# A change to a kernel

A Trainium2 kernel in raw Bass. Each change is traced through the code before it is run; then its result is given, and at the end why.

## The inputs

The reference program's inputs, by name, type and shape:

~~~text
x: float32 [8, 64, 64, 96]
L0_conv_in_proj_w: float32 [384, 96]
L0_conv_conv_w: float32 [192, 1, 3, 3]
L0_conv_conv_b: float32 [192]
L0_conv_x_proj_w: float32 [4, 38, 192]
L0_conv_dt_proj_w: float32 [4, 192, 6]
L0_conv_dt_proj_b: float32 [4, 192]
L0_conv_A_logs: float32 [768, 16]
L0_conv_Ds: float32 [768]
L0_conv_ln_g: float32 [192]
L0_conv_ln_b: float32 [192]
L0_conv_out_proj_w: float32 [96, 192]
L1_conv_W1: float32 [384, 96]
L1_conv_b1: float32 [384]
L1_conv_W2: float32 [96, 384]
L1_conv_b2: float32 [96]
L1_conv_coef: float32 [384, 3]
~~~

## The kernel

This version passes the check below. Parts that the changes do not touch are left out, as marked.

~~~python
from contextlib import ExitStack
import numpy as np
import concourse.bass as bass
from concourse import mybir
ALU = mybir.AluOpType
ACT = mybir.ActivationFunctionType
AX = mybir.AxisListType
F32 = mybir.dt.float32
F32R = mybir.dt.float32r
NB = 8
HW = 64
L = HW * HW
C = 96
ND = 192
NS = 16
NK = 4
NR = 6
HID = 384
PADW = HW + 2
TC = 1024
NCH = L // TC
NG = 4
NJ = 3
HC2 = C // 2
NU = 100
COLS = 5
PX = COLS * NU
NQ = NU // COLS
def namer(nc, ctx, prefix):
    def sem(name):
        return ctx.enter_context(nc.semaphore(f"{prefix}_{name}"))
    return sem
def split_product(e, o, w, x, first=True, last=True):
    for i, (p, q) in enumerate(((0, 0), (0, 1), (1, 0))):
        r = e.matmul(o, w[p], x[q], start=first and i == 0, stop=last and i == 2)
# ... lines 36 to 43 left out
def pre_phase(nc, ctx, T, S):
    sem = namer(nc, ctx, "pre")
# ... lines 46 to 56 left out
    ps = S["psum"]
# ... lines 58 to 91 left out
    def sync(e):
# ... lines 93 to 105 left out
        for b in range(NB):
            for q in range(4):
                e.wait_ge(job_out, conv_job(b, q, 1) + 1)
                store(conv_slot(b, q), "xa", b, 0, q)
                if 4 * b + q:
                    store_wide(*divmod(4 * b + q - 1, 4))
# ... lines 112 to 119 left out
    def tensor(e):
# ... lines 121 to 123 left out
        def bank(job):
            if job >= NBANK:
                e.wait_ge(job_out, job - NBANK + 1)
            return ps[job % NBANK][0:C, :]
        def project(b, job, col, h0):
            o = bank(job)
            split_product(e, o, [w[:, col:col + C] for w in wins],
                          [x[:, h0 + 1:h0 + 9, 1:HW + 1] for x in xp[b % 2]]).then_inc(job_done)
        def conv(b, job, h0):
            o = bank(job)
# ... lines 134 to 152 left out
    def vector(e):
        def stats(b):
# ... lines 155 to 162 left out
            e.scalar_tensor_tensor(mv[:, 1:2], mv[:, 0:1], mv[:, 0:1], mv[:, 1:2], ALU.mult, ALU.add).then_inc(stat_step)
# ... lines 164 to 166 left out
            e.scalar_tensor_tensor(mv[:, 4:5], mv[:, 2:3], mv[:, 2:3], mv[:, 3:4], ALU.mult, ALU.subtract).then_inc(stat_step)
            e.wait_ge(stat_rstd, b + 1)
            e.scalar_tensor_tensor(mv[:, 7:8], mv[:, 2:3], -1.0, mv[:, 6:7], ALU.mult, ALU.mult).then_inc(stat_step)
        def wide(b, q):
# ... lines 171 to 175 left out
            for t in range(9):
                v = xc[b % 2][:, q * 16 + t // 3:q * 16 + t // 3 + 16, t % 3:t % 3 + HW]
                if t == 0:
                    e.tensor_scalar(acc, v, cww[:, 0:1], None, ALU.mult).then_inc(tap_done)
                else:
                    e.wait_ge(tap_done, n + t)
                    e.scalar_tensor_tensor(acc, v, cww[:, t:t + 1], acc, ALU.mult, ALU.add).then_inc(tap_done)
# ... lines 183 to 187 left out
        for t in range(9):
            e.tensor_tensor(cwr[:, t, :], win[:, 0:C], cwr[:, t, :], ALU.mult).then_inc(weights_split)
# ... lines 190 to 200 left out
    def scalar(e):
# ... lines 202 to 218 left out
        for b in range(NB):
            for r in range(8):
# ... lines 221 to 224 left out
                e.copy(xc[b % 2][:, r * 8 + 1:r * 8 + 9, 1:HW + 1],
                       ps[job % NBANK][0:C, :].rearrange("p (h w) -> p h w", w=HW)).then_inc(job_out)
            for q in range(4):
# ... lines 228 to 234 left out
                if 4 * b + q:
                    wide_silu(*divmod(4 * b + q - 1, 4))
# ... lines 237 to 243 left out
                if q == 0 and b + 1 < NB:
                    rstd(b + 1)
                if q == 1 and b + 1 < NB:
                    normalise(b + 1)
        wide_silu(NB - 1, 3)
    def pool(e):
        for t in (xp[0][0], xp[0][1], xc[0], xp[1][0], xp[1][1], xc[1]):
            a = t[:].bitcast(F32) if t.dtype == F32R else t[:]
            for v in (a[:, 0, :], a[:, PADW - 1, :], a[:, 1:HW + 1, 0:1], a[:, 1:HW + 1, HW + 1:PADW]):
                e.memset(v, 0.0).then_inc(pads_set)
        e.wait_ge(pads_set, 24)
        for b in range(NB):
            v = xt[b % 2][:].rearrange("p (h w) -> p h w", w=HW)
            hi, lo = (t[:, 1:HW + 1, 1:HW + 1] for t in xp[b % 2])
            e.wait_ge(normed, b + 1)
            if b >= 2:
                e.wait_ge(job_done, NJOB * (b - 1))
            e.tensor_copy(hi, v).then_inc(hi_made)
            e.wait_ge(hi_made, b + 1)
            e.tensor_tensor(lo, v, hi, ALU.subtract).then_inc(split_made)
    run_block(nc, sync, tensor, vector, scalar, pool)
def scan_phase(nc, ctx, T, S):
    sem = namer(nc, ctx, "scan")
    NBLK = TC // 128
    GDIAG, GPOOL, GSCALE, GDIRECT = 2, 3, 1, 0
    CLOADS = ((2, 3), (0,), (1,))
    DIRECT, DIAGONAL, SCALED = 0, 1, 2
    ORDER = (2, 2, 2, 0, 3, 3, 3, 0, 1, 1, 1, 0)
    KIND = tuple(DIRECT if g == GDIRECT else SCALED if g == GSCALE else DIAGONAL for g in ORDER)
    ON = (GDIAG, GSCALE, GPOOL)
# ... lines 274 to 281 stand in the diff
    FILL_AHEAD = 2
    wx = T("wx", [C, NK, 2, 128])
    dtw = T("dtw", [C + NR, NK * ND], F32R)
    dtm = T("dtm", [C + NR, 2])
    dtb = T("dtb", [C, NK * 2])
    am = T("am", [128, NK * 2 * NJ * NG])
    selb = T("selb", [C, 128], F32R)
    selt = T("selt", [C, NDIAG], F32R)
    sely = T("sely", [128, 32])
    u = T("u", [C, 2, L])
    yt = T("yt", [C, TC])
    yp = T("yp", [C, TC])
    ds = T("ds", [C, 2, NK])
    dsum = T("dsum", [C, 2])
    idn = T("idn", [128, 128])
    dg = T("dg", [C, 2, C])
    dlr = T("dlr", [128, NSLOT, TC])
    dur = T("dur", [128, NDUR, TC])
    crep = T("crep", [128, NG, TC])
    NE, NH, NHC = 3, 4, 6
    E = T("E", [128, NE, TC])
    H = T("H", [128, NH, TC])
    HC = T("HC", [128, NHC, TC])
    dlt = T("dlt", [128, TC])
    dl, bc = (dlt[0:C, :], yt[:]), dlt[C:128, :]
    dlu = T("dlu", [C, TC])
    blt = T("blt", [128, NBLK * NDIAG])
    diag = T("diag", [128, 4, NBLK, 128])
    sdl = T("sdl", [128, NBLK, 2, NJ, 4, 32])
    diagp = T("diagp", [128, 4, NBLK, 128])
    dluT = T("dluT", [128, NBLK, 2, C])
    sx = T("sx", [C + NR, 2, TC], F32R)
    car = T("car", [128, 2 * NJ * NG])
    psum = S["psumall"]
    P = [psum[:, i * 1024:(i + 1) * 1024] for i in range(NP)]
    yps = psum[:, 3072:4096]
    selbf = crep[0:C, 0, 0:128]
    seltf = crep[0:C, 1, 0:NDIAG]
    dtwf = HC[0:C + NR, 0, 0:NK * ND]
    dtwt = HC[0:C + NR, 1, 0:NK * ND]
# ... lines 322 to 325 left out
    steps = [(b, k, ci, half) for b in range(NB) for k in KORDER[b % 2] for ci in range(NCH) for half in range(2)]
    NSTEP = len(steps)
    NCHUNK = NSTEP // 2
    NUNIT = 12 * NSTEP
    NACT = 4 * NBLK
    consts_in = sem("consts_in")
    a_made = sem("a_made")
    ve_set = sem("ve_set")
    dtw_made = sem("dtw_made")
    u_in = [[sem(f"u_in{h}{i}") for i in range(NCH)] for h in range(2)]
    x_done = sem("x_done")
    sx_copied = sem("sx_copied")
    sx_split = sem("sx_split")
    dt_done = sem("dt_done")
    dl_made = sem("dl_made")
    dlu_made = sem("dlu_made")
    lt_done = sem("lt_done")
    lt_copied = sem("lt_copied")
    bt_done = sem("bt_done")
    bt_copied = sem("bt_copied")
    diag_made = sem("diag_made")
    scaled = sem("scaled")
    dl_out = [sem(f"dl_out{i}") for i in range(2)]
    dlu_out = sem("dlu_out")
    bc_copied = sem("bc_copied")
    bc_out = sem("bc_out")
    dlr_in = [sem(f"dlr_in{i}") for i in range(NSLOT)]
    dur_in = [sem(f"dur_in{i}") for i in range(NDUR)]
    crep_in = [sem(f"crep_in{i}") for i in range(len(CLOADS))]
    fill_done = sem("fill_done")
    mul_done = sem("mul_done")
    pool_diag_made = sem("pool_diag_made")
# ... lines 358 to 363 stand in the diff
    y_stored = sem("y_stored")
    skip_made = sem("skip_made")
    yp_in = sem("yp_in")
    yp_added = sem("yp_added")
    def t_of(k, ci):
        return TC * (ci if k < 2 else NCH - 1 - ci)
    def view(k, h, t0, n):
        if k % 2 == 0:
            return u[:, h, t0:t0 + n]
        return u[:, h, :].rearrange("p (h w) -> p w h", w=HW)[:, t0 // HW:(t0 + n) // HW, :]
    def shaped(ap, k):
        return ap if k % 2 == 0 else ap.rearrange("p (w h) -> p w h", h=HW)
    def place(un):
        m, x = divmod(un, 12)
        return steps[m] + (m, ORDER[x], x % NJ)
    def kind(un):
        return KIND[un % 12]
    def muls(un):
        n, r = divmod(un, 12)
        return n * KIND.count(DIRECT) + KIND[:r].count(DIRECT)
    def last_of(m, **want):
# ... lines 385 to 390 stand in the diff
        return 64 * ((NJ * m + j) // NSLOT + 1)
    def before(m, j):
        i = NJ * m + j - NSLOT
        return divmod(i, NJ) if i >= 0 else None
    def dur_slot(m, j):
        return (NJ * m + j) % NDUR
    def dur_loaded(m, j):
        return 64 * ((NJ * m + j) // NDUR + 1)
    def load_of(g):
        return next(i for i, groups in enumerate(CLOADS) if g in groups)
    def cell(un):
        b, k, ci, half, m, g, j = place(un)
        return (half * NJ + j) * NG + g
    def has_carry(un):
        return 0 <= un < NUNIT and place(un)[2] < NCH - 1
    def carries(un):
        m, x = divmod(un, 12)
        line, rest = divmod(m, 2 * NCH)
        return 6 * (line * (2 * NCH - 2) + min(rest, 2 * NCH - 2)) + (x // 2 + 1 if rest < 2 * NCH - 2 else 0)
    def second(m):
        return m % (NK * 2 * NCH) >= 4 * NCH
    def seconds(m):
        line, rest = divmod(m, NK * 2 * NCH)
        return line * 4 * NCH + max(0, rest - 4 * NCH)
    def rows_wait(e, m):
        b, k, ci, _ = steps[m]
        if k == KORDER[b % 2][0]:
            for h in range(2):
                e.wait_ge(u_in[h][t_of(k, ci) // TC], 16 * (b + 1))
    def side_jobs(n, x):
        c = n // 2 + 1
        jobs = []
        if n % 2 == 0:
            if x == 4 and c < NCHUNK:
                jobs += [("x", c)]
            if x == 6 and c < NCHUNK:
                jobs += [("dt", 2 * c)]
            if x == 8 and c < NCHUNK:
                jobs += [("dt", 2 * c + 1)]
            if x == 10 and c < NCHUNK:
                jobs += [("bt", c)]
        elif c < NCHUNK:
            if x == 1:
                jobs += [("lt", 2 * c)]
            if x == 6:
                jobs += [("lt", 2 * c + 1)]
        return jobs
    ring = [("x", 0), ("dt", 0), ("bt", 0), ("lt", 0), ("dt", 1), ("lt", 1)] + [("unit", un) for un in range(FILL_AHEAD)]
    for un in range(NUNIT):
        if un + FILL_AHEAD < NUNIT:
            ring += [("unit", un + FILL_AHEAD)]
        ring += side_jobs(*divmod(un, 12))
    place_of = {job: i for i, job in enumerate(ring)}
    released = {"unit": scan_done, "x": sx_split, "dt": dl_made, "bt": bt_copied, "lt": lt_copied}
    def bank(*job):
# ... lines 446 to 453 stand in the diff
        def load_rows(b, ci, half):
            t0 = t_of(KORDER[b % 2][0], ci)
            e.dma_start(u[:, half, t0:t0 + TC], S["xa"][b, half, :, t0:t0 + TC]).then_inc(u_in[half][t0 // TC], 16)
        def next_rows(m, half):
            b, k, ci, _ = steps[m]
            if k == KORDER[b % 2][-1] and b + 1 < NB:
                e.wait_ge(y_copied, m + 1)
                load_rows(b + 1, ci, half)
        def out_dlu(m):
            if m >= 2:
                for j in range(NJ):
                    e.wait_ge(dur_in[dur_slot(m - 2, j)], dur_loaded(m - 2, j))
            e.wait_ge(dlu_made, m + 1)
            e.dma_start(S["dlu"][m % 2], dlu[:]).then_inc(dlu_out, 16)
        def in_dur(m, j):
            e.wait_ge(dlu_out, 16 * (m + 1))
            if NJ * m + j >= NDUR:
                mb, jb = divmod(NJ * m + j - NDUR, NJ)
                e.wait_ge(mul_done, muls(last_of(mb, j=jb, kinds=(DIRECT,))) + 1)
            i = dur_slot(m, j)
            for q in range(4):
                e.dma_start(dur[32 * q:32 * q + 32, i, :], S["dlu"][m % 2][32 * j:32 * j + 32, :]).then_inc(dur_in[i], 16)
        def in_dlr(m, j):
            e.wait_ge(dl_out[m % 2], 16 * (m // 2 + 1))
            if before(m, j):
                mb, jb = before(m, j)
                e.wait_ge(exp_done, last_of(mb, j=jb) + 1)
            i = slot(m, j)
            for q in range(4):
                e.dma_start(dlr[32 * q:32 * q + 32, i, :], S["dl"][m % 4][32 * j:32 * j + 32, :]).then_inc(dlr_in[i], 16)
        def in_crep(c, i):
# ... lines 485 to 491 stand in the diff
                            S["bc"][c % 2, 4 * g0 + q:4 * (g0 + n - 1) + q + 1:4, :].partition_broadcast(32)).then_inc(crep_in[i], 16)
        def load_y(m):
            if m == NSTEP or not second(m):
                return
            b, k, ci, half = steps[m]
            t0 = t_of(k, ci)
            e.wait_ge(y_stored, 16 * (steps.index((b, (k + 2) % NK, NCH - 1 - ci, half)) + 1))
            if seconds(m):
                e.wait_ge(yp_added, seconds(m))
            e.dma_start(yp[:], S["yk"][b, k % 2, half, :, t0:t0 + TC]).then_inc(yp_in, 16)
        for ci in range(NCH):
            load_rows(0, ci, 0)
            load_rows(0, ci, 1)
        for i in range(len(CLOADS)):
            in_crep(0, i)
        out_dlu(0)
        for j in range(NJ):
            in_dlr(0, j)
            if j < NDUR:
                in_dur(0, j)
        out_dlu(1)
        for n in range(NSTEP):
            c = n // 2 + 1
            more = n + 1 < NSTEP
            if more:
                in_dlr(n + 1, 0)
            if n % 2 == 0 and n:
                in_crep(c - 1, 1)
                in_crep(c - 1, 2)
            in_dur(n, 2)
            if n % 2 and n + 2 < NSTEP:
# ... lines 523 to 531 left out
            if n % 2 and c < NCHUNK:
                in_crep(c, 0)
            if n % 2 == 0 and n + 2 < NSTEP:
# ... lines 535 to 537 left out
        e.wait_ge(y_stored, 16 * NSTEP)
    def tensor(e):
        def project(c, sub):
            b, k, ci, _ = steps[2 * c]
            t0 = t_of(k, ci) + sub * 512
# ... lines 543 to 545 left out
            o = bank("x", c)[:, sub * 512:(sub + 1) * 512]
# ... lines 547 to 555 left out
        def delta(m):
            b, k, ci, half = steps[m]
            bank_free(e, "dt", m)
            e.wait_ge(sx_split, m // 2 + 1)
            for sub in range(2):
                r = e.matmul(bank("dt", m)[0:C, sub * 512:(sub + 1) * 512], dtw[:, k * ND + half * C:k * ND + (half + 1) * C],
                             sx[:, m // 2 % 2, sub * 512:(sub + 1) * 512], start=True, stop=True)
            r.then_inc(dt_done)
        def spread(o, c):
            for sub in range(2):
                r = e.matmul(o[:, sub * 512:(sub + 1) * 512], selb[:], sx[0:C, c % 2, sub * 512:(sub + 1) * 512],
                             start=True, stop=True)
            return r
        def turn_b(c):
            o = bank("bt", c)
            bank_free(e, "bt", c)
            e.wait_ge(sx_split, c + 1)
            for k in range(NBLK):
                r = e.matmul(o[:, NDIAG * k:NDIAG * (k + 1)], sx[0:C, c % 2, k * 128:(k + 1) * 128], selt[:], start=True, stop=True)
            r.then_inc(bt_done)
        def turn(m):
            o = bank("lt", m)
            bank_free(e, "lt", m)
            e.wait_ge(dlu_made, m + 1)
            for k in range(NBLK):
                at = k // 4 * 512 + k % 4 * C
                r = e.transpose(o[:, at:at + C], dlu[:, k * 128:(k + 1) * 128], idn[0:C, 0:C])
            r.then_inc(lt_done)
        def fill(un):
            if un >= NUNIT:
                return
            b, k, ci, half, m, g, j = place(un)
            bank_free(e, "unit", un)
            if kind(un) == DIRECT:
                e.wait_ge(sx_split, m // 2 + 1)
                spread(bank("unit", un), m // 2).then_inc(fill_done)
            elif kind(un) == SCALED:
                e.wait_ge(scaled, NACT * (m // 2 + 1))
                for i in range(NBLK):
                    r = e.transpose(bank("unit", un)[:, i * 128:(i + 1) * 128],
                                    sdl[:, i, m % 2, j, :, :].rearrange("p q d -> p (q d)"), idn[:])
                r.then_inc(fill_done)
            else:
                e.wait_ge(lt_copied, m + 1)
                if g == GPOOL:
                    e.wait_ge(pool_diag_made, PARTS * (m // 2 + 1))
                else:
                    e.wait_ge(diag_made, NACT * (m // 2 + 1))
                for i in range(NBLK):
                    for q in range(4):
                        r = e.matmul(bank("unit", un)[32 * q:32 * q + 32, i * 128:(i + 1) * 128],
                                     dluT[:, i, m % 2, 32 * j:32 * j + 32], diagp[:, q, i, :] if g == GPOOL else diag[:, q, i, :],
                                     start=True, stop=True)
                r.then_inc(fill_done)
        def sum_y(i, sub):
            m, g = divmod(i, NG)
            b, k, ci, half = steps[m]
            cols = slice(sub * 512, (sub + 1) * 512)
            if sub == 0 and g == 0 and m:
                e.wait_ge(y_copied, m)
            if g == 0 and second(m):
                e.wait_ge(yp_in, 16 * (seconds(m) + 1))
                r = e.matmul(yps[0:C, cols], idn[0:C, 0:C], yp[:, cols], start=True, stop=False)
                if sub:
                    r.then_inc(yp_added)
            if g == 0 and k == 0:
                t0 = t_of(k, ci) + sub * 512
# ... lines 623 to 629 stand in the diff
            if sub:
                r.then_inc(y_summed)
        e.wait_ge(consts_in, NCONST)
        e.wait_ge(ve_set, 2)
        e.wait_ge(dtw_made, 4)
        def side_job(name, n):
            if name == "x":
                project(n, 0)
                project(n, 1)
            elif name == "dt":
                delta(n)
            elif name == "bt":
                turn_b(n)
            else:
                turn(n)
        side_job("x", 0)
        side_job("dt", 0)
        side_job("bt", 0)
        side_job("lt", 0)
        side_job("dt", 1)
        side_job("lt", 1)
        for un in range(FILL_AHEAD):
            fill(un)
        for un in range(NUNIT + 12):
            n, x = divmod(un, 12)
            fill(un + FILL_AHEAD)
            if un >= 5 and (un - 5) % 3 < 2 and (un - 5) // 3 < NG * NSTEP:
                sum_y((un - 5) // 3, (un - 5) % 3)
            if n == NSTEP:
                continue
            for job in side_jobs(n, x):
                side_job(*job)
    def vector(e):
        def split(c):
            e.wait_ge(sx_copied, c + 1)
            e.tensor_tensor(sx[64:C + NR, c % 2, :], bank("x", c)[64:C + NR, :], sx[64:C + NR, c % 2, :], ALU.subtract).then_inc(sx_split)
        def multiply(un):
            m, j = un // 12, un % 3
            e.wait_ge(fill_done, un + 1)
            e.wait_ge(dur_in[dur_slot(m, j)], dur_loaded(m, j))
            e.tensor_tensor(bank("unit", un), dur[:, dur_slot(m, j), :], bank("unit", un), ALU.mult).then_inc(mul_done)
        def scan(un):
            b, k, ci, half, m, g, j = place(un)
            cc = cell(un)
            init = 0.0 if ci == 0 else car[:, cc:cc + 1]
            decay, drive = E[:, un % NE, :], bank("unit", un)
            if kind(un) == DIRECT:
                e.wait_ge(mul_done, muls(un) + 1)
# ... lines 678 to 692 stand in the diff
        e.tensor_copy(dtw[:], dtwf).then_inc(dtw_made)
        e.wait_ge(dtw_made, 1)
        e.tensor_tensor(dtwt, dtwf, dtw[:], ALU.subtract).then_inc(dtw_made)
        e.wait_ge(dtw_made, 2)
        e.tensor_scalar(dtwt, dtwt, dtm[:, 1:2], None, ALU.mult).then_inc(dtw_made)
        e.wait_ge(dtw_made, 3)
        e.scalar_tensor_tensor(dtw[:], dtw[:], dtm[:, 0:1], dtwt, ALU.mult, ALU.add).then_inc(dtw_made)
        e.tensor_reduce(dsum[:], ds[:], AX.X, ALU.add).then_inc(skip_made)
        e.wait_ge(skip_made, 1)
        for half in range(2):
            e.tensor_scalar(dg[:, half, :], idn[0:C, 0:C], dsum[:, half:half + 1], None, ALU.mult).then_inc(skip_made)
        split(0)
        for un in range(NUNIT):
            n, x = divmod(un, 12)
            c = n // 2 + 1
# ... lines 708 to 713 stand in the diff
        def project(c):
# ... lines 715 to 724 stand in the diff
            e.wait_ge(dt_done, m + 1)
            if m >= 2:
                e.wait_ge(dl_out[m % 2], 16 * (m // 2))
                e.wait_ge(dlu_made, m - 1)
            if m % 2 and m > 3:
                e.wait_ge(y_stored, 16 * (m - 3))
            e.activation(dl[m % 2], bank("dt", m)[0:C, :], ACT.Softplus, bias=dtb[:, kk:kk + 1]).then_inc(dl_made)
        def turn_b(c):
            e.wait_ge(bt_done, c + 1)
            if c:
                e.wait_ge(diag_made, NACT * c)
                e.wait_ge(scaled, NACT * c)
                e.wait_ge(pool_diag_made, PARTS * c)
            e.copy(blt[:].rearrange("p (n k) -> p k n", k=NBLK),
                   bank("bt", c)[:, 0:NBLK * NDIAG].rearrange("p (k n) -> p k n", n=NDIAG)).then_inc(bt_copied)
        def turn(m):
            o = bank("lt", m)
            e.wait_ge(lt_done, m + 1)
            if m >= 2:
                e.wait_ge(fill_done, last_of(m - 2, kinds=(DIAGONAL,)) + 1)
                e.wait_ge(scaled, NACT * (m // 2))
            e.copy(dluT[:, :, m % 2, :].rearrange("p (s k) c -> p s k c", s=2),
                   o.rearrange("p (s x) -> p s x", s=2)[:, :, 0:NBLK // 2 * C].rearrange("p s (k c) -> p s k c", c=C)).then_inc(lt_copied)
        def diagonal(c, i):
            if i == 0:
                e.wait_ge(bt_copied, c + 1)
                if c:
                    e.wait_ge(fill_done, last_of(2 * c - 1, g=GDIAG) + 1)
            q, blk = divmod(i, NBLK)
            n = 4 * NBLK * ON.index(GDIAG) + i
            e.mul(diag[:, q, blk, :], idn[:], blt[:, n:n + 1]).then_inc(diag_made)
        def scale(c, i):
            if i == 0:
                e.wait_ge(bt_copied, c + 1)
                e.wait_ge(lt_copied, 2 * c + 2)
                if c:
                    e.wait_ge(fill_done, last_of(2 * c - 1, g=GSCALE) + 1)
            q, blk = divmod(i, NBLK)
            n = 4 * NBLK * ON.index(GSCALE) + i
            e.mul(sdl[:, blk, :, :, q, :].rearrange("p h j d -> p (h j) d"),
                  dluT[:, blk, :, :].rearrange("p h (j d) -> p (h j) d", d=32), blt[:, n:n + 1]).then_inc(scaled)
        def weights(c, first, n):
            for i in range(first, first + n):
                if i < NACT:
                    diagonal(c, i)
                else:
                    scale(c, i - NACT)
        def exp(un):
            if un >= NUNIT:
                return
            b, k, ci, half, m, g, j = place(un)
            ae = ((k * 2 + half) * NJ + j) * NG + g
            e.wait_ge(dlr_in[slot(m, j)], loaded(m, j))
            if un >= NE:
                e.wait_ge(scan_done, un - NE + 1)
# ... lines 780 to 789 stand in the diff
                e.wait_ge(y_stored, 16 * m)
            if m % 2 == 0:
                e.wait_ge(dl_out[1], 16 * min(m // 2 + 2, NSTEP // 2))
                e.wait_ge(dlu_made, min(m + 4, NSTEP))
            e.copy(yt[:], yps[0:C, :]).then_inc(y_copied)
        def out_dl(m):
            if m >= 4:
                for j in range(NJ):
                    e.wait_ge(dlr_in[slot(m - 4, j)], loaded(m - 4, j))
            e.wait_ge(dl_made, m + 1)
            e.dma_start(S["dl"][m % 4], dl[m % 2]).then_inc(dl_out[m % 2], 16)
        def out_bc(c):
            if c >= 2:
                for i in range(len(CLOADS)):
                    e.wait_ge(crep_in[i], 64 * (c - 1))
            e.wait_ge(bc_copied, c + 1)
            e.dma_start(S["bc"][c % 2], bc[NR:NR + NS, :]).then_inc(bc_out, 16)
        def store_y(m):
            b, k, ci, half = steps[m]
            t0 = t_of(k, ci)
            e.wait_ge(y_copied, m + 1)
            e.dma_start(S["yk"][b, k % 2, half, :, t0:t0 + TC], yt[:]).then_inc(y_stored, 16)
        e.preload_act_table_set("exp_and_others")
        e.wait_ge(consts_in, NCONST)
        e.activation(am[:], am[:], ACT.Exp).then_inc(a_made)
        e.wait_ge(a_made, 1)
        e.mul(am[:], am[:], -1.0).then_inc(a_made)
        e.wait_ge(ve_set, 1)
        project(0)
        out_bc(0)
        delta(0)
        out_dl(0)
        turn_b(0)
        turn(0)
        delta(1)
        out_dl(1)
        turn(1)
        e.wait_ge(a_made, 2)
        made = sum(DIAGS[:24 - DIAG_AT])
        weights(0, 0, NACT)
        exp(0)
        exp(1)
        weights(0, NACT, made - NACT)
        for un in range(NUNIT + 12):
            n, x = divmod(un, 12)
            c = n // 2 + 1
            exp(un + 2)
            if n < NSTEP and n % 2 == 0 and c < NCHUNK:
                if x == 6:
                    out_bc(c)
                if x == 9:
                    out_dl(2 * c)
                if x == 11:
                    out_dl(2 * c + 1)
            if x == 6 and n:
                store_y(n - 1)
            if un % 2 == 0 and has_carry(un - 1):
                carry(un - 1)
            if x == 5 and n:
                copy_y(n - 1)
            if n == NSTEP:
                continue
            if n % 2 == 0:
                if x == 5 and c < NCHUNK:
                    project(c)
                if x == 8 and c < NCHUNK:
                    delta(2 * c)
                if x == 10 and c < NCHUNK:
                    delta(2 * c + 1)
                if x == 11 and c < NCHUNK:
                    turn_b(c)
            elif c < NCHUNK:
                if x == 4:
                    turn(2 * c)
                if x == 8:
                    turn(2 * c + 1)
            y = (12 * n + x - DIAG_AT) % 24
            d = c if 12 * (n % 2) + x >= DIAG_AT else c - 1
            if d < NCHUNK:
                weights(d, sum(DIAGS[:y]), DIAGS[y])
    def pool(e):
        def delta(m):
            b, k, ci, half = steps[m]
            e.wait_ge(dl_made, m + 1)
            if m:
                e.wait_ge(dlu_out, 16 * m)
                e.wait_ge(lt_done, m)
            rows_wait(e, m)
            e.tensor_tensor(shaped(dlu[:], k), shaped(dl[m % 2], k), view(k, half, t_of(k, ci), TC), ALU.mult).then_inc(dlu_made)
        def diagonal(c, part):
            n = 4 // PARTS
            lo = NBLK * (4 * ON.index(GPOOL) + part * n)
            e.wait_ge(bt_copied, c + 1)
            if c:
                e.wait_ge(fill_done, last_of(2 * c - 1, g=GPOOL) + 1)
            e.affine_select(diagp[:, part * n:(part + 1) * n, :, :].rearrange("p q k t -> p (q k) t"),
                            blt[:, lo:lo + n * NBLK].unsqueeze(2).to_broadcast([128, n * NBLK, 128]),
                            pattern=[[0, n * NBLK], [1, 128]], compare_op=ALU.is_equal, fill=0.0, base=0,
                            channel_multiplier=-1).then_inc(pool_diag_made)
        def weigh(un):
            b, k, ci, half, m, g, j = place(un)
            e.wait_ge(scan_done, un + 1)
# ... lines 892 to 898 stand in the diff
            diagonal(0, part)
# ... lines 900 to 911 stand in the diff
                    delta(n + 2)
                if x in POOL_AT and c < NCHUNK:
                    diagonal(c, POOL_AT.index(x))
    run_block(nc, sync, tensor, vector, scalar, pool)
def post_phase(nc, ctx, T, S):
    sem = namer(nc, ctx, "post")
    jm = T("jm", [C, C])
    lng = T("lng", [C, 2])
    lnb = T("lnb", [C, 2])
    eps = T("eps2", [128, 1])
    wo = T("wo", [C, 2, C])
    w1t = T("w1t", [128, HID])
    b1 = T("b1", [128, 3])
    w2s = T("w2s", [128, 3, C])
    co = T("co", [128, 3, 3])
    b2 = T("b2", [1, C])
    crb = T("crb", [128, C])
    ut = T("ut", [128, NU])
    uth = T("uth", [128, NU])
    dn = T("dn", [NU, 64])
    g2 = T("g2", [128, 128])
    one = T("one", [128, 128])
    y = T("y", [128, 2, L])
    HH = HW // 2
    x1 = T("x1", [128, 2, C, HH])
    t1 = T("t1", [128, 64 * NU])
    t2 = T("t2", [NU, C, NU])
    NTERM = 4
    tmp = T("tmp", [C, NTERM, 1024])
# ... lines 941 to 954 left out
    ps = S["psum"]
# ... lines 956 to 1051 left out
    def bank(key):
        return banks[key][0]
# ... lines 1054 to 1145 left out
    def tensor(e):
# ... lines 1147 to 1157 left out
        def gather(b):
# ... lines 1159 to 1161 left out
            for t in range(NLN):
# ... lines 1163 to 1172 left out
                if t >= FIRST:
# ... lines 1174 to 1176 left out
                    for w in range(4):
                        for h in range(2):
                            for at in (0, 64):
                                r = e.matmul(o[at:at + 64, w * C:(w + 1) * C], yv[:, h, 8 * n + 2 * w + at // 64, :], wo[:, h, :],
# ... lines 1181 to 1205 left out
        def up(b, n):
# ... lines 1207 to 1209 left out
            for i in range(4):
                for at, c in ((0, 0), (64, HC2)):
                    for w in (0, 64):
                        p = at + w // 2
# ... lines 1214 to 1222 left out
        def down_h(b, n):
            o = take(e, ("down_h", b, n))
            e.wait_ge(main_ac, count(("down_w", b, n)))
            for at in (0, 64):
                r = e.matmul(o[at:at + 64, 0:8 * HH], dn[:], t2[:, 8 * n:8 * n + 8, at // 64:HW:2], start=True, stop=True)
            r.then_inc(down_h_done)
        def wide(b, t):
# ... lines 1230 to 1234 left out
            for i in range(COLS):
                for at in (0, 64):
                    r = e.matmul(o[at:at + 64, i * NU:(i + 1) * NU], t1v[at:at + 64, :, COLS * t + i], uth[at:at + 64, :],
# ... lines 1238 to 1273 left out
    def vector(e):
# ... lines 1275 to 1278 left out
        e.tensor_tensor(cr[:], bank(("cr",))[0:1, 0:C], b2[:], ALU.add).then_inc(side_ve)
        e.wait_ge(cr_spread, 1)
        e.tensor_copy(crb[:], bank(("crb",))[:, 0:C]).then_inc(side_ve)
        def gather(b):
# ... lines 1283 to 1295 left out
            for t in range(NLN):
                if 4 <= t < 12:
                    q = t - 4
                    e.wait_ge(rstd_made, 8 * b + q + 1)
                    for h in range(2):
                        v = y[0:C, h, q * 512:(q + 1) * 512]
                        r = e.tensor_tensor(v, v, rs[:, q % 2, :], ALU.mult)
                    r.then_inc(scaled)
                if 1 <= t < 9:
                    q = t - 1
                    e.wait_ge(meaned, 8 * b + q + 1)
                    for h in range(2):
                        v = y[0:C, h, q * 512:(q + 1) * 512]
                        r = e.tensor_tensor(v, v, bank(("mean", b, q))[0:C, :], ALU.subtract)
                    r.then_inc(side_ve)
                if t >= FIRST:
# ... lines 1312 to 1316 left out
                    e.tensor_tensor(v, v, bank(("project", b, n))[:, 0:4 * C].rearrange("p (w c) -> p c w", c=C),
# ... lines 1318 to 1324 left out
            for c0, at in ((0, 0), (HC2, 64)):
                e.tensor_reduce(s12[:, 0, at:at + HC2], xb(b)[:, c0:c0 + HC2, :], AX.X,
# ... lines 1327 to 1329 left out
            for c0, at in ((0, 0), (HC2, 64)):
                e.tensor_reduce(s12[:, 1, at:at + HC2], xsq[:, c0:c0 + HC2, :], AX.X,
# ... lines 1332 to 1337 left out
            e.tensor_copy(cm[:, 0:2], bank(("stat", b, 0))[:, 0:2]).then_inc(side_ve)
            yield
            o = bank(("stat", b, 1))
# ... lines 1341 to 1343 left out
            e.scalar_tensor_tensor(cm[:, 4:5], o[:, 0:1], cm[:, 2:3], cm[:, 3:4], ALU.mult, ALU.subtract).then_inc(side_ve)
# ... lines 1345 to 1349 left out
            e.tensor_tensor(w1s[1][:, p, :], bank(("stat", b, 2))[:, 0:HID], w1s[0][:, p, :], ALU.subtract).then_inc(side_ve)
# ... lines 1351 to 1353 left out
            e.tensor_tensor(b1p[:, p, :], b1[:], bank(("stat", b, 3))[:, 0:3], ALU.subtract).then_inc(side_ve)
            yield
        def up(b, n):
# ... lines 1357 to 1359 left out
            e.tensor_copy(t1[:, n * 4 * NU:(n + 1) * 4 * NU], bank(("up", b, n))[:, 0:4 * NU]).then_inc(main_ve)
        def down_h(b, n):
# ... lines 1362 to 1365 left out
            e.tensor_tensor(xc, xc, bank(("down_h", b, n))[:, 0:8 * HH].rearrange("p (c h) -> p c h", h=HH), ALU.add).then_inc(main_ve)
        def wide(b, t):
            e.wait_ge(hi_made, NQ * b + t + 1)
            e.tensor_tensor(xu[1][:, t % 2, :], bank(("wide", b, t))[:, 0:PX], xu[0][:, t % 2, :], ALU.subtract).then_inc(main_ve)
        def hidden(b, q):
            for i in range(3):
                v = hs[:, q % 2, i, :]
                e.wait_ge(lin_made, 3 * NQ * b + 3 * q + i + 1)
                e.scalar_tensor_tensor(v, bank(("hidden", b, q, i))[:, 0:PX], b1p[:, b % 2, i:i + 1], v, ALU.add,
                                       ALU.mult).then_inc(main_ve)
        def back(b, q):
# ... lines 1377 to 1379 left out
            e.tensor_copy(t2[:, :, COLS * q:COLS * (q + 1)],
                          bank(("back", b, q))[0:NU, 0:COLS * C].rearrange("p (h c) -> p c h", c=C)).then_inc(main_ve)
# ... lines 1382 to 1397 left out
    def scalar(e):
# ... lines 1399 to 1401 left out
        def gather(b):
            for _ in range(IDLE + NT):
                yield
            for t in range(NLN):
# ... lines 1406 to 1412 left out
                if 3 <= t < 11:
# ... lines 1414 to 1418 left out
                    e.activation(v, bank(("var", b, q))[0:C, :], ACT.Ln, bias=eps[0:C, :]).then_inc(side_ac)
# ... lines 1420 to 1448 left out
            e.copy(w1s[0][:, b % 2, :], o[:, 0:HID]).then_inc(w1_hi)
# ... lines 1450 to 1456 left out
        def up(b, n):
# ... lines 1458 to 1460 left out
            e.copy(t1[:, n * 4 * NU:(n + 1) * 4 * NU], bank(("up", b, n))[:, 0:4 * NU]).then_inc(main_ac)
        def down_w(b, n):
            e.wait_ge(down_w_done, 12 * b + n + 1)
            e.copy(t2[:, 8 * n:8 * n + 8, 0:HW],
                   bank(("down_w", b, n))[0:NU, :].rearrange("p (c h) -> p c h", h=HW)).then_inc(main_ac)
        def wide(b, t):
# ... lines 1467 to 1469 left out
            e.copy(xu[0][:, t % 2, :], bank(("wide", b, t))[:, 0:PX]).then_inc(hi_made)
        def hidden(b, q):
            for i in range(3):
# ... lines 1473 to 1476 left out
                e.activation(hs[:, q % 2, i, :], bank(("hidden", b, q, i))[:, 0:PX], ACT.Identity, bias=b1a[:, b % 2, i:i + 1],
# ... lines 1478 to 1492 left out
    def pool(e):
# ... lines 1494 to 1501 left out
        def gather(b):
# ... lines 1503 to 1518 left out
            for t in range(NLN):
                if 5 <= t < 13:
# ... lines 1521 to 1524 left out
                    for h in range(2):
                        v = y[0:C, h, q * 512:(q + 1) * 512]
                        r = e.tensor_tensor(v, v, sz[:, q % 2, h, :], ALU.mult)
# ... lines 1528 to 1567 left out
def build_program(nc, S):
    with ExitStack() as top:
        psum = top.enter_context(nc.psum_tensor("psum", [128, 4096], F32))
        S["psumall"] = psum
        S["psum"] = [psum[:, i * 512:(i + 1) * 512] for i in range(8)]
        for name, shape in (("xa", [NB, 2, C, L]), ("sz", [NB, 2, C, L]), ("yk", [NB, 2, 2, C, L]),
                            ("dl", [4, C, TC]), ("dlu", [2, C, TC]), ("bc", [2, NS, TC])):
            S[name] = nc.dram_tensor(f"scr_{name}", shape, F32, kind="Internal").ap()
        for phase in (pre_phase, scan_phase, post_phase):
            with ExitStack() as ctx:
                def T(n, shape, dt=F32):
                    return ctx.enter_context(nc.sbuf_tensor(n, shape, dt))
# ... lines 1580 to 1584 left out
def constants():
# ... lines 1586 to 1597 left out
    dtm = np.zeros((C + NR, 2), f)
# ... lines 1599 to 1606 left out
    up = (1 + waves.sum(2)) / HW
    waves[:, :, -1] /= 2
    dn = (1 + waves.sum(2)).T / NU
# ... lines 1610 to 1614 left out
def lay_out(i):
# ... lines 1616 to 1624 left out
    wx[:, C:C + NR] = xp[:, 0:6]
    wx[:, C + NR:C + NR + NS] = xp[:, NR + NS:]
    wx[:, C + NR + NS:C + NR + NS + 4] = xp[:, NR + 8:NR + 12]
    dt = k["L0_conv_dt_proj_w"].transpose(2, 0, 1).reshape(NR, NK * ND)
    dtw = np.zeros((C + NR, NK * ND), np.float32)
# ... lines 1630 to 1654 left out
def kernel(**inputs):
    import concourse.bacc as _bacc
    from concourse.bass_utils import run_bass_kernel_spmd as _run
# ... lines 1658 to 1660 left out
    arrays, S = {}, {}
    for name, a in data.items():
        arrays[f"in_{name}"] = a
        S[name] = nc.dram_tensor(f"in_{name}", a.shape, mybir.dt.from_np(a.dtype), kind="ExternalInput").ap()
    S["out"] = nc.dram_tensor("out_0_dram", (NB, 128, C * HW // 2), F32, kind="ExternalOutput").ap()
# ... lines 1666 to 1668 left out
~~~

## The check

Each version is built for the chip and then run in the instruction-level simulator with its race detector on. The run must end, and the outputs must be finite and agree with the reference within bounds. A version can fail by a data race, a semaphore race, a deadlock, NaN or inf, wrong values, a read of memory that it has not written, or a refusal by the build. The simulator fills memory that was never written with NaN and refuses most reads of bytes that still belong to an earlier tile.

## Change 1, to the kernel above

~~~diff
--- before.py
+++ after.py
@@ -274,8 +274,9 @@
     NDIAG = 4 * len(ON)
     DIAGS = (3, 5, 3, 3, 5, 5, 3, 5, 4, 5, 5, 5, 5, 4, 4, 0, 0, 0, 0, 0, 0, 0, 0, 0)
     DIAG_AT = 14
+    OWN = tuple(n % 2 == 1 and x in (8, 9) for n in range(2) for x in range(12))
     PARTS = 2
-    POOL_AT = (7, 9)
+    POOL_AT = (8, 9)
     NSLOT = 4
     NDUR = 2
     NP = 3
@@ -358,6 +359,7 @@
     exp_done = sem("exp_done")
     scan_done = sem("scan_done")
     hc_done = sem("hc_done")
+    own_hc_done = sem("own_hc_done")
     carried = sem("carried")
     y_summed = sem("y_summed")
     y_copied = sem("y_copied")
@@ -385,6 +387,15 @@
         return max(un for un in range(12 * m, 12 * m + 12)
                    if want.get("g", place(un)[5]) == place(un)[5] and want.get("j", un % 3) == un % 3
                    and kind(un) in want.get("kinds", (DIRECT, DIAGONAL, SCALED)))
+    def own(un):
+        return OWN[un % 24]
+    def owns(un):
+        return un // 24 * sum(OWN) + sum(OWN[:un % 24])
+    def others(un):
+        return un - owns(un)
+    in_H = [un for un in range(NUNIT) if not own(un)]
+    def ends(t, a, b):
+        return t[:, a:b + 1:b - a] if b > a else t[:, a:b - 1 if b else None:b - a]
     def slot(m, j):
         return (NJ * m + j) % NSLOT
     def loaded(m, j):
@@ -446,8 +457,17 @@
         return P[place_of[job] % NP]
     def bank_free(e, *job):
         i = place_of[job] - NP
-        if i >= 0:
-            e.wait_ge(released[ring[i][0]], ring[i][1] + 1)
+        if i < 0:
+            return
+        name, n = ring[i]
+        if name == "unit" and own(n):
+            e.wait_ge(own_hc_done, owns(n + 1))
+            if has_carry(n):
+                e.wait_ge(carried, carries(n))
+        else:
+            e.wait_ge(released[name], n + 1)
+            if name == "x":
+                e.wait_ge(bc_copied, n + 1)
     def sync(e):
         for t, n in consts:
             e.dma_start(t, S[n]).then_inc(consts_in, 16)
@@ -485,7 +505,9 @@
             e.wait_ge(bc_out, 16 * (c + 1))
             groups = CLOADS[i]
             if c:
-                e.wait_ge(hc_done, max(last_of(2 * c - 1, g=g) for g in groups) + 1)
+                last = max(last_of(2 * c - 1, g=g) for g in groups)
+                e.wait_ge(hc_done, others(last + 1))
+                e.wait_ge(own_hc_done, owns(last + 1))
             g0, n = groups[0], len(groups)
             for q in range(4):
                 e.dma_start(crep[32 * q:32 * q + 32, g0:g0 + n, :],
@@ -623,7 +645,9 @@
                 e.wait_ge(skip_made, 3)
                 e.matmul(yps[0:C, cols], dg[:, half, :], u[:, half, t0:t0 + 512], start=not second(m), stop=False)
             if sub == 0:
-                e.wait_ge(hc_done, 3 * (i + 1))
+                e.wait_ge(hc_done, others(3 * (i + 1)))
+                if owns(3 * (i + 1)) > owns(3 * i):
+                    e.wait_ge(own_hc_done, owns(3 * (i + 1)))
             for j in range(NJ):
                 r = e.matmul(yps[32 * j:32 * j + 32, cols], sely[:], HC[:, (3 * i + j) % NHC, cols],
                              start=g == 0 and k != 0 and not second(m), stop=g == NG - 1)
@@ -678,15 +702,25 @@
             else:
                 e.wait_ge(fill_done, un + 1)
             e.wait_ge(exp_done, un + 1)
-            if un >= NH:
-                e.wait_ge(hc_done, un - NH + 1)
-            if has_carry(un - NH):
-                e.wait_ge(carried, carries(un - NH))
+            out, at = H[:, others(un) % NH, :], others(un) - NH
+            if own(un):
+                out = drive
+            elif at >= 0:
+                e.wait_ge(hc_done, at + 1)
+                if has_carry(in_H[at]):
+                    e.wait_ge(carried, carries(in_H[at]))
             if ci:
                 e.wait_ge(carried, carries(un - 24))
             step = 1 if k < 2 else -1
-            e.tensor_tensor_scan(H[:, un % NH, ::step], decay[:, ::step], drive[:, ::step], init,
+            e.tensor_tensor_scan(out[:, ::step], decay[:, ::step], drive[:, ::step], init,
                                  ALU.mult, ALU.add).then_inc(scan_done)
+        def weigh(un):
+            b, k, ci, half, m, g, j = place(un)
+            e.wait_ge(scan_done, un + 1)
+            e.wait_ge(crep_in[load_of(g)], 64 * (m // 2 + 1))
+            if un >= NHC:
+                e.wait_ge(y_summed, (un - NHC) // 3 + 1)
+            e.tensor_tensor(HC[:, un % NHC, :], bank("unit", un), crep[:, g, :], ALU.mult).then_inc(own_hc_done)
         e.wait_ge(consts_in, NCONST)
         e.tensor_copy(selt[:], seltf).then_inc(ve_set)
         e.tensor_copy(selb[:], selbf).then_inc(ve_set)
@@ -708,6 +742,8 @@
             if kind(un) == DIRECT:
                 multiply(un)
             scan(un)
+            if own(un):
+                weigh(un)
             if c < NCHUNK and n % 2 == 0 and x == 6:
                 split(c)
     def scalar(e):
@@ -715,10 +751,10 @@
             e.wait_ge(x_done, c + 1)
             if c >= 2:
                 e.wait_ge(fill_done, 24 * (c - 1))
+            e.copy(sx[:, c % 2, :], bank("x", c)[0:C + NR, :]).then_inc(sx_copied)
             if c:
                 e.wait_ge(bc_out, 16 * c)
             e.copy(bc, bank("x", c)[C:128, :]).then_inc(bc_copied)
-            e.copy(sx[:, c % 2, :], bank("x", c)[0:C + NR, :]).then_inc(sx_copied)
         def delta(m):
             b, k, ci, half = steps[m]
             kk = k * 2 + half
@@ -780,10 +816,12 @@
             e.activation(E[:, un % NE, :], dlr[:, slot(m, j), :], ACT.Exp, scale=am[:, ae:ae + 1]).then_inc(exp_done)
         def carry(un):
             last = TC - 1 if place(un)[1] < 2 else 0
-            c0, c1 = cell(un - 1), cell(un)
-            cells = car[:, c0:c1 + 1:c1 - c0] if c1 > c0 else car[:, c0:c1 - 1 if c1 else None:c1 - c0]
             e.wait_ge(scan_done, un + 1)
-            e.copy(cells, H[:, (un - 1) % NH:un % NH + 1, last]).then_inc(carried)
+            ends_in = H[:, :, last], others(un - 1) % NH, others(un) % NH
+            if own(un):
+                at = [place_of["unit", v] % NP for v in (un - 1, un)]
+                ends_in = psum[:, last:NP * TC:TC], at[0], at[1]
+            e.copy(ends(car, cell(un - 1), cell(un)), ends(*ends_in)).then_inc(carried)
         def copy_y(m):
             e.wait_ge(y_summed, NG * (m + 1))
             if m:
@@ -892,7 +930,7 @@
             e.wait_ge(crep_in[load_of(g)], 64 * (m // 2 + 1))
             if un >= NHC:
                 e.wait_ge(y_summed, (un - NHC) // 3 + 1)
-            e.tensor_tensor(HC[:, un % NHC, :], H[:, un % NH, :], crep[:, g, :], ALU.mult).then_inc(hc_done)
+            e.tensor_tensor(HC[:, un % NHC, :], H[:, others(un) % NH, :], crep[:, g, :], ALU.mult).then_inc(hc_done)
         delta(0)
         delta(1)
         for part in range(PARTS):
@@ -900,12 +938,12 @@
         for un in range(NUNIT + 1):
             n, x = divmod(un, 12)
             c = n // 2 + 1
-            if un:
+            if un and not own(un - 1):
                 weigh(un - 1)
             if n == NSTEP:
                 break
             if n % 2 == 0:
-                if x == 8 and n + 2 < NSTEP:
+                if x == 9 and n + 2 < NSTEP:
                     delta(n + 2)
             else:
                 if x == 2 and n + 2 < NSTEP:
~~~

### Trace

1. The hunks, in order.
- `OWN` marks positions 20 and 21 of every 24 units; `POOL_AT` goes from (7, 9) to (8, 9).
- New semaphore `own_hc_done`.
- New helpers `own`, `owns`, `others`, `in_H`, `ends`.
- `bank_free`: a bank last held by an own unit waits on `own_hc_done` and `carried`; after an "x" job also on `bc_copied`.
- `in_crep` and `sum_y` wait on `hc_done` through `others` and on `own_hc_done` through `owns`.
- `scan`: the `H` slot is `others(un) % NH`; own units scan in place into their PSUM bank; new Vector `weigh` reads the bank and `crep`, writes `HC`.
- Scalar `project`: the `sx` copy moves before the `bc` copy.
- `carry`: the source goes through `ends`, from `psum` for own units.
- Pool: `weigh` reindexed and skipped for own units; even-step `delta` moves from x == 8 to x == 9.

2. Counts. `owns`(20, 21, 22, 24, 45) = 0, 1, 2, 2, 3. `others`(19, 20, 21, 22, 23, 24) = 19, 20, 20, 20, 21, 22. `in_H` = 0..19, 22, 23, 24, ... Unit 20 has x = 8, g = `ORDER[8]` = 1, SCALED, j = 2; unit 21 has g = 1, j = 0. Neither is DIRECT, so `multiply` does not touch them. NSTEP = 8·4·4·2 = 256, NUNIT = 3072.

3. Does an `H` slot get overwritten early? Unit 22 writes slot 20 % 4 = 0, `at` = 16, waits `hc_done` >= 17, the Pool weigh of `in_H[16]` = 16, which used slot 0. Unit 24: slot 22 % 4 = 2, `at` = 18. Unit 26: others 24, slot 0, `at` = 20, `hc_done` >= 21; the 21st increment is the weigh of unit 22. `carries(22)` = 6 + 10 // 2 + 1 = 12, the copy of pair (22, 23). Last unit 3071: others = 3071 − 256 = 2815, slot 3, waits 2812 of 2816 increments. The reuse is guarded on every trip.

4. Does `ends` pick the right pair? `carry(un)` is called for odd `un`, pair (un − 1, un). Own units come as an even-aligned pair, so `others(un - 1)` is even for every non-own pair: slots (0, 1) or (2, 3), ascending, and `H[:, :, last][:, a:a+2:1]` is the old slice. For the own pair, the ring places are needed.

5. The ring. Places 0..5 are the side jobs, unit 0 at 6, unit 1 at 7. In step 1: trip un = 18 appends unit 20, then `("lt", 2c + 1)`, since x == 6; un = 19 appends unit 21; un = 20 unit 22; un = 21 unit 23; un = 22 unit 24. Counting: unit 13 at 23 after four side jobs in step 0, unit 14 at 24, unit 15 at 25, lt 2 at 26, units 16..20 at 27..31, lt 3 at 32, unit 21 at 33, 22 at 34, 23 at 35, 24 at 36. Unit 20 has bank 31 % 3 = 1, unit 21 bank 0. A chunk adds 30 places, so these banks repeat. `ends(t, 1, 0)` gives `t[:, 1:None:-1]`, elements 1 then 0: columns 1024 + last and last. The matching cells for half 1 are (3 + 2)·4 + 1 = 21 and (3 + 0)·4 + 1 = 13; `car[:, 21:12:-8]` gives 21, 13. In the last chunk no lt job is appended, but there ci = 3 and `has_carry` is false.

6. Is the bank of an own unit refilled early? Place 34 (unit 22) follows unit 20: `own_hc_done` >= `owns(21)` = 1 and `carried` >= `carries(20)` = 6 + 4 + 1 = 11, the pair (20, 21). Place 36 (unit 24) follows unit 21: `own_hc_done` >= 2, `carried` >= `carries(21)` = 11. Both readers finish before the TensorE write.

7. Does that close a cycle? `fill(22)` waits for `carry(21)`, which waits `scan_done` >= 22. TensorE issues `fill(21)` before `fill(22)`. Scalar issues `carry(21)` on trip un = 22, after `exp(24)`, and `exp` waits `scan_done` >= un − NE + 1 = 22, which is scan 21 alone. The `dlr` slot for (m = 2, j = 0) needs `exp_done` of (0, 2). Vector `weigh(20)` waits `y_summed` >= 14 // 3 + 1 = 5; `sum_y(4, 1)` is issued on trip 18, ahead of `fill(22)` on trip 20. `weigh(21)` waits 6; `sum_y(5, 1)` is issued on trip (21 − 5) = 16, that is un = 21, after `fill(22)` on trip 20. `fill(22)` needs only `weigh(20)` and `carry(21)`, and scan 21 precedes `weigh(21)` on Vector. `fill(23)` needs `lt_copied`, from `turn` on Scalar's trip 20. No cycle forms here.

8. Who touches bank 0 after scan 21? Vector issues `weigh(21)`: `e.tensor_tensor(HC[:, un % NHC, :], bank("unit", un), crep[:, g, :], ALU.mult)`, reading psum columns 0..1023 on 128 partitions. Its waits are `scan_done` >= 22, `crep_in` and `y_summed` >= 6. Scalar's `carry(21)` waits `scan_done` >= 22 and reads one column of the same 1024 range, on all 128 partitions: column 1023 for k < 2, column 0 otherwise. `weigh` has no wait on `carried`, and `carry` none on `own_hc_done`. Does `y_summed` >= 6 order them indirectly? `sum_y(5, 1)` is issued after `fill(22)`, and `bank_free` of `fill(22)` holds TensorE on `carried` >= 11. So `y_summed` reaches 6 only after `carry(21)` completed. `weigh(21)` comes after the carry.

9. And bank 1? `weigh(20)` precedes scan 21 on Vector. `carry(21)` reads column 1024 + last after `scan_done` >= 22. The Trainium skill, page "PSUM — Partial Sum Buffer", states that ScalarE and VectorE reads of one bank and quadrant at once collide, and that the Vector queue is strict FIFO. It states no completion order for Vector outright, so it is left open here whether `scan_done` >= 22 proves `weigh(20)` complete. Scan 21 is a 1024-element instruction behind it on the same engine, and both accesses are reads. This is the weakest link; it is a possible, not a certain, report.

10. `sum_y`. i = 6 covers units 18, 19, 20: `hc_done` >= `others(21)` = 20, `own_hc_done` >= 1. i = 7 covers 21, 22, 23: `hc_done` >= 22, `own_hc_done` >= 2. All three `HC` slots are written first.

11. `in_crep(1, i)`. Step 1: g = 2, 3 last at 18, `others(19)` = 19; g = 0 last at 23, `others(24)` = 22; g = 1 at x = 8, 9, 10, last 22, `others(23)` = 21 and `owns(23)` = 2. The Vector reads of `crep` finish before the reload.

12. `project`. The `sx` copy still follows the `fill_done` wait, the `bc` copy the `bc_out` wait. `sx_split` no longer covers the `bc` read, and the added `bc_copied` wait does. Vector `split` waits only `sx_copied` >= c + 1 and reads `bank("x", c)[64:C + NR, :]`, partitions 64..101. The `bc` copy now comes later on Scalar and reads partitions 96..127 of the same banks. Both touch quadrant 96..127, sharing partitions 96..101. `split` has no wait on `bc_copied`; the `bc` copy waits only on `bc_out`. Before the change the `bc` copy ran ahead of the `sx` copy. Now the `sx_copied` increment releases `split(c)` while the `bc` copy may still be ahead or running, already at c = 0, where `split(0)` is waiting and the `bc` copy, next on Scalar, has no wait. By step 9's rule this is an unordered ScalarE and VectorE access of one bank and quadrant.

13. Remaining places. The in-place scan has one PSUM input, fp32 output, `decay` and `init` in SBUF. Pool `delta` at x == 9 and `diagonal` at x == 8 keep their waits; `bt_copied` comes from the previous step. Sync lines 523 to 537 are left out.

14. Weighing. Counts, slots and banks agree, and no cycle was found. The pair in step 12 is unordered from chunk 0 on, ahead of the pair in step 9. Both are read against read, so a detector that counts only writes would stay silent. The forecast is a PSUM bank conflict at `project(0)` against `split(0)`.

Verdict before the run: it fails with a data race (chance of passing: 50 in 100).

### Result

The version failed with a data race.

~~~text
PsumBankConflict: PSUM bank conflict (core 0): DVE READ(psum) and the earlier Activation READ(psum) both use PSUM bank 0, partitions 96-127, and nothing orders them: the earlier instruction is Activation instruction #316 and engine DVE is only synchronized with Activation instructions through #315.
Prior Instruction I-117136 : ACT TensorCopy out=[dt.float32@dlt_set+98304:[[1024, 32], [1, 1024]]] in=[dt.float32@psum_set+393216:[[4096, 32], [1, 1024]]]  update:S[scan_bc_copied]++1
Current Instruction I-97099 : DVE TensorTensor wait:S[scan_sx_copied]>=1 out=[dt.float32r@sx_set+131072:[[2048, 38], [1, 1024]]] in=[dt.float32@psum_set+262144:[[4096, 38], [1, 1024]], dt.float32r@sx_set+131072:[[2048, 38], [1, 1024]]] op=AluOpType.subtract  update:S[scan_sx_split]++1
~~~

## Trying a fix

Step 12 found it: `sx_copied` >= 1 covers Activation through #315, while the `bc` copy is #316. Its 32 partitions meet the last six of `split`'s 38 in quadrant 96-127. `split` needs `bc_copied`; waiting there keeps the changed copy order.

~~~diff
--- before.py
+++ after.py
@@ -687,4 +687,5 @@
         def split(c):
             e.wait_ge(sx_copied, c + 1)
+            e.wait_ge(bc_copied, c + 1)
             e.tensor_tensor(sx[64:C + NR, c % 2, :], bank("x", c)[64:C + NR, :], sx[64:C + NR, c % 2, :], ALU.subtract).then_inc(sx_split)
         def multiply(un):
~~~

`bc_copied` >= c + 1 puts both Scalar reads before `split(c)` in every chunk. The `bc` copy depends on `bc_out` of the previous chunk and never on `split(c)`, so no new cycle appears; the old copy order held the same waits. What remains is the pair of step 9, `weigh(20)` against `carry(21)`, which the first fault may have hidden. The later `scan_done` increment probably covers it, so a pass is likely. Chance of passing: 82 in 100.

The patched version passed the check.

The run confirms that `split` lacked order after the `bc` copy; it was not run on a chip. The patch cures the fault. It gives up the overlap of `split` with the `bc` copy and its `bc_out` wait. It also leaves the change's `bc_copied` wait in `bank_free` redundant, since `sx_split` now implies it. A `sx_split` wait ahead of the `bc` copy would be another place, not run. The hunks were not tested singly.

## Why change 1 failed

The rule comes from the Trainium skill, "PSUM — Partial Sum Buffer": two engines may not access one bank and 32-partition quadrant at once, reads included. Before the change the `bc` copy stood ahead of the copy whose increment `split` awaits, on Scalar's strict FIFO queue, so that one wait covered both reads. The wait that the change added in `bank_free` holds TensorE only.

A chip would be harmed when the two reads overlap: `PSUM_COLLISION`, status 1004, and mostly wrong read data.

The trace in hindsight. Step 12 decided it, with the right pair, chunk and quadrant. Two details elsewhere are false. Step 7 says `fill(22)` needs only `weigh(20)` and `carry(21)`, yet unit 22 is SCALED, so it also waits on `scaled`. Step 13 calls Sync lines 523 to 537 left out, while lines 532 to 534 are printed.

The result settles step 14's doubt: the checker reports read against read.

Step 9's pair, `weigh(20)` against `carry(21)`, remains in the patched version, and the check reported nothing there. That fits a synchronisation counted through an instruction number, since scan 21 follows `weigh(20)` on Vector.

Step 2's NSTEP assumed four entries in the unprinted `KORDER`. Step 7's finding of no cycle rested partly on left-out Sync lines; the patched version ran to its end without a deadlock.

To carry over. When two PSUM accesses on one engine swap places, list every other engine that waits on the semaphore of the access that moved forward. Check whether the access now left behind shares a bank and 32-partition quadrant with anything that engine accesses before some wait orders the two, reads included.
